# MFCC front end, attention and top-two routed expert feed-forward over sixteen clips

A Trainium2 kernel in raw Bass, and a series of changes to it. Each change is traced through the code, then its result is given.

The kernel runs a spectral front end per clip, then attention over 12 heads in three groups of four, then a gated feed-forward over eight routed experts and one shared part. Five instruction streams are written by hand, and semaphores whose counts are functions of the batch `b` order them. PE cycles score tiles through three two-bank PSUM slots: `A` tiles feed the row maxima on the vector engine, `B` tiles feed the exponentials on the scalar engine, and `F` and `P` tiles prepare the feed-forward and a later batch. PV outputs collect in a fourth slot, banks 6 and 7, which the feed-forward also uses. The sync queue stores and reloads the operand stacks through DRAM and writes the result, while Pool adds residuals and computes the routing.

## The inputs

The reference program's inputs, by name, type and shape:

~~~text
x: float32 [16, 120000]
L0_tok_mel_filters: float32 [40, 51]
L0_tok_dct: float32 [13, 40]
L0_tok_w_proj: float32 [13, 192]
L0_tok_b_proj: float32 [192]
L0_attn_U_Q: float32 [96, 192]
L0_attn_V_Q: float32 [192, 96]
L0_attn_U_K: float32 [96, 192]
L0_attn_V_K: float32 [192, 96]
L0_attn_U_V: float32 [96, 192]
L0_attn_V_V: float32 [192, 96]
L0_attn_bias_q: float32 [192]
L0_attn_bias_k: float32 [192]
L0_attn_bias_v: float32 [192]
L0_attn_M_U: float32 [16, 64]
L0_attn_M_V: float32 [64, 16]
L0_ffn_gate_w: float32 [8, 192]
L0_ffn_gate_b: float32 [8]
L0_ffn_W1: float32 [8, 192, 192]
L0_ffn_B1: float32 [8, 192]
L0_ffn_W3: float32 [8, 192, 192]
L0_ffn_B3: float32 [8, 192]
L0_ffn_W2: float32 [8, 96, 192]
L0_ffn_B2: float32 [8, 192]
L0_ffn_Ws1: float32 [192, 192]
L0_ffn_Bs1: float32 [192]
L0_ffn_Ws3: float32 [192, 192]
L0_ffn_Bs3: float32 [192]
L0_ffn_Ws2: float32 [96, 192]
L0_ffn_Bs2: float32 [192]
~~~

## The kernel

This version passes the check below. Parts that the changes do not touch are left out, as marked.

~~~python
import concourse.bass as bass
from concourse import mybir
from contextlib import ExitStack
import itertools
B, T = 16, 120000
FRAME, STEP = 100, 160
NF = 1 + (T - FRAME) // STEP
BINS = FRAME // 2 + 1
NMEL, NMFCC = 40, 13
E, R, RM = 192, 96, 64
H, D = 12, 16
HG, G3 = 4, 3
TP, J = 125, 6
HC = 375
NX, I = 8, 96
NE1 = NX + 1
NFF = NE1 * I
CH = (NFF + 127) // 128
U = 2 * CH
ALPHA, LIMIT, EPS = 1.702, 7.0, 1e-5
XS = 1024.0
SLOTS = 6
QPARTS = ((0, 3, 0), (3, 2, 1), (5, 1, 2))
KPARTS = ((0, 3), (3, 2), (5, 1))
KROWS = SLOTS * D
MROWS = 3
TILES = HG * J
LEAD = TILES + 8
NPAIR = B * G3 * TILES
PV_COLS = ((0, 188), (188, 375), (375, 563), (563, 750))
PV_FROM = HG + 1
PV_LAST = range(len(PV_COLS) * (J - 1), len(PV_COLS) * J)
TURN_O = 3
MT_AT = 18
NPRE, NPREP = 9, 3
PRE_AFTER = {2: (0, 1), 6: (2,), 8: (3,), 10: (4,), 12: (5,), 15: (6,), 17: (7,), 19: (8,)}
PRE_RESTS = {k + 1: tiles[0] - 2 for k, tiles in PRE_AFTER.items() if 2 <= tiles[0] < 6}
PREP_AFTER = {12: (0, 1), 15: (2,)}
def schedule(prep=False, pre=None, a_tiles=TILES):
    tiles = []
    for k in range(TILES):
        tiles.append(("A", k) if k < a_tiles else ("M", k) if k == MT_AT and a_tiles > 15 else None)
        tiles.append(("B", k))
        if prep:
            tiles += [("F", i) for i in PREP_AFTER.get(k, ())]
        if pre is not None:
            tiles += [("P", i, pre) for i in PRE_AFTER.get(k, ())]
    assert len(tiles) % 3 == 0
    return tiles
def first_schedule():
    tiles = [("P", i, 0) for i in range(NPRE)]
    tiles += [("P", i, 1) for i in range(NPRE)]
    tiles += [("A", n - LEAD) for n in range(LEAD)] + [None]
    assert len(tiles) % 3 == 0
    return tiles
# ... lines 56 to 58 left out
    def begin(self, m):
        self.m, self.k = m, 0
# ... lines 61 to 64 left out
    def end(self):
        assert self.per == self.k, (self.per, self.k)
def build(nc, x, melT, dct, w_proj, b_proj, vqT, uqh, vkT, uk, vvT, uv, bqh, bk, bv, muT, mv, gwT, gb,
          w1, b1, w3, b3, w2, b2, dft, ident, tri4, tri8, sel, out):
    fp32, bf16, fp16, i32 = mybir.dt.float32, mybir.dt.bfloat16, mybir.dt.float16, mybir.dt.int32
    ALU, ACT, AX = mybir.AluOpType, mybir.ActivationFunctionType, mybir.AxisListType
    ctx = ExitStack()
    with ctx:
        def sb(name, shape, dt):
            return ctx.enter_context(nc.sbuf_tensor(name, shape, dt))
        def sem(name):
            return ctx.enter_context(nc.semaphore(name))
        h0_dram = nc.dram_tensor("h0_scratch", (B, TP, J * E), fp32, kind="Internal").ap()
        qk_dram = nc.dram_tensor("qk_scratch", (B, 2, 3, E, NF), bf16, kind="Internal").ap()
        v_dram = nc.dram_tensor("v_scratch", (B, TP, J * H * 32), fp32, kind="Internal").ap()
# ... lines 80 to 100 left out
        V = sb("V", [TP, G3, J, HG, 32], fp32)
        vtmp = sb("vtmp", [TP, J, H, 32], fp32)
        OT = sb("OT", [128, NF], fp32)
# ... lines 104 to 181 left out
        ps = ctx.enter_context(nc.psum_tensor("ps", [128, 8, 512], fp32))
        def slot(s, rows=128, n=HC):
            return ps[0:rows, 2 * s:2 * s + 2, 0:n]
# ... lines 185 to 187 left out
        setup_amax, scales_ready, ch_pool = sem("setup_amax"), sem("scales_ready"), sem("ch_pool")
        fr_loaded = [sem(f"fr_loaded{i}") for i in range(4)]
        fr_turned, frT_ready, dft_done, power_ready = sem("fr_turned"), sem("frT_ready"), sem("dft_done"), sem("power_ready")
        mel_done, log_ready, h0_done, h0_copied = sem("mel_done"), sem("log_ready"), sem("h0_done"), sem("h0_copied")
        h0_stored = [sem(f"h0_stored{i}") for i in range(2)]
        hp_loaded, ha_loaded = sem("hp_loaded"), sem("ha_loaded")
        var1_ready, rstd1_ready, ln1_ready, x_turned = sem("var1_ready"), sem("rstd1_ready"), sem("ln1_ready"), sem("x_turned")
        xA_ready, xB_ready, proj_done, part1_ready = sem("xA_ready"), sem("xB_ready"), sem("proj_done"), sem("part1_ready")
        raw_ready, rest_ready, part2_ready, parts_ready = sem("raw_ready"), sem("rest_ready"), sem("part2_ready"), sem("parts_ready")
        parts_stored, v_ready, v_stored = sem("parts_stored"), sem("v_ready"), sem("v_stored")
        v_loaded = [sem(f"v_loaded{g}") for g in range(G3)]
        stacks_loaded = [sem(f"stacks_loaded{g}") for g in range(G3)]
        maxrows_loaded = [sem(f"maxrows_loaded{g}") for g in range(G3)]
# ... lines 201 to 212 left out
        def wait(eng, s, value):
            if not isinstance(value, int) or value > 0:
                eng.wait_ge(s, value)
        MUL, ADD, SUB, MAX, MIN = ALU.mult, ALU.add, ALU.subtract, ALU.max, ALU.min
# ... lines 217 to 242 left out
            m = b + tile[2]
            if k < 2:
                return (xA_ready, xB_ready)[k], m + 1
            return (raw_ready, 4 * m + k - 1) if k < 6 else (v_ready, 3 * m + k - 5)
        PLAIN, FIRST = schedule(), first_schedule()
        SECTIONS = (schedule(prep=True), PLAIN, schedule(pre=2))
        LAST_A = NPAIR - LEAD - (NPAIR - 2 * TILES)
        def in_slot(tiles):
            return [(tile, p % 3) for p, tile in enumerate(tiles) if tile is not None]
        block = ctx.enter_context(nc.Block())
        @block.sync
        def _(sp):
            for dst, src in tok_loads:
                sp.dma_start(dst, src).then_inc(tok_loaded, 16)
            def load_frames(b, q):
                src = x[bass.ds(b, 1), :].rearrange("o (p j s) -> (o p) j s", p=TP, j=J)[:, :, 0:FRAME]
                sp.dma_start(frames[:, q], src).then_inc(fr_loaded[q], 16)
            def store_h0(b, q):
                sp.wait_ge(h0_copied, b + 1)
                dst = h0_dram[bass.ds(b, 1)].rearrange("o p e -> (o p) e")
                sp.dma_start(dst, h0t[:, q % 2, :]).then_inc(h0_stored[q % 2], 16)
            for q in range(4):
                load_frames(q, q)
            for dst, src in late_loads:
                sp.dma_start(dst, src).then_inc(late_loaded, 16)
            for q in range(4):
                store_h0(q, q)
                load_frames(q + 4, q)
# ... lines 271 to 282 left out
            def load_hP(m):
                wait(sp, x_turned, 2 * m)
                sp.dma_start(hP, h0_row(m)).then_inc(hp_loaded, 16)
            def load_hA(m):
# ... lines 287 to 289 left out
            def store_parts(m):
                sp.wait_ge(parts_ready, 4 * (m + 1))
                for t in range(4):
                    rows = 128 if t % 2 == 0 else E - 128
                    r0 = 128 * (t % 2)
                    dst = qk_dram[bass.ds(m, 1), t // 2, :, r0:r0 + rows, :].rearrange("o c f t -> (o f) c t")
                    sp.dma_start(dst, parts[0:rows, t]).then_inc(parts_stored, 16)
            def store_v(m):
                sp.wait_ge(v_ready, 3 * (m + 1))
                dst = v_dram[bass.ds(m, 1)].rearrange("o p c -> (o p) c")
                sp.dma_start(dst, vtmp[:].rearrange("p j h c -> p (j h c)")).then_inc(v_stored, 16)
            def load_stacks(m, g):
                free_at = None if isinstance(m, int) and m == 0 else sp.snap(72 * m + 24 * g - 48)
                used_at = None if isinstance(m, int) and m == 0 else sp.snap(18 * m + 6 * g - 12)
                if g == 0:
                    sp.wait_ge(parts_stored, 64 * (m + 1))
                if free_at is not None:
                    sp.wait_ge(b_done, free_at)
                h0 = g * HG * D
                for s0, n, part in QPARTS:
                    for s in range(s0, s0 + n):
                        src = qk_dram[bass.ds(m, 1), 0, part, h0:h0 + HG * D, :].rearrange("o (h d) t -> (o d) h t", h=HG)
                        sp.dma_start(qs[16 * s:16 * s + 16, g, :].rearrange("p (h t) -> p h t", h=HG), src).then_inc(stacks_loaded[g], 16)
                for s0, n in KPARTS:
                    for s in range(s0, s0 + n):
                        src = qk_dram[bass.ds(m, 1), 1, s - s0, h0:h0 + HG * D, :].rearrange("o (h d) t -> (o d) h t", h=HG)
                        sp.dma_start(ks[16 * s:16 * s + 16, g, :].rearrange("p (h t) -> p h t", h=HG), src).then_inc(stacks_loaded[g], 16)
                if g == 0:
                    sp.wait_ge(v_stored, 16 * (m + 1))
                if used_at is not None:
                    sp.wait_ge(pv_done, used_at)
                src = v_dram[bass.ds(m, 1)].rearrange("o p (j c) -> (o p) j c", j=J)[:, :, 128 * g:128 * g + 128]
                sp.dma_start(V[:, g].rearrange("p j h c -> p j (h c)"), src).then_inc(v_loaded[g], 16)
            def load_maxrows(m, g):
                sp.wait_ge(mT_ready, 3 * m + g + 1)
                for c in range(3):
                    dst = qs[KROWS + c:KROWS + c + 1, g, :].rearrange("o (r t) -> o r t", r=TILES)
                    sp.dma_start(dst, mTs[TILES * c:TILES * c + TILES, :]).then_inc(maxrows_loaded[g], 16)
            def store_y(m):
                for n in range(2):
                    sp.wait_ge(y_added, 2 * m + n + 1)
                    dst = out[bass.ds(m, 1)].rearrange("o (p j) e -> (o p) j e", j=J)[:, 3 * n:3 * n + 3, :]
                    sp.dma_start(dst, hB[:, 3 * n:3 * n + 3, :]).then_inc(y_stored, 16)
            def body(b, do_ffn=True, do_pre=True, more=True, nxt=True):
                if do_ffn:
                    load_hA(b)
                load_maxrows(b, 1)
                if nxt:
                    load_stacks(b + 1, 0)
                if do_ffn:
                    store_y(b - 1)
                load_maxrows(b, 2)
                if nxt:
                    load_stacks(b + 1, 1)
                if do_pre and more:
                    load_hP(b + 3)
                if nxt:
                    load_maxrows(b + 1, 0)
                if do_pre:
                    store_parts(b + 2)
                    store_v(b + 2)
                if nxt:
                    load_stacks(b + 1, 2)
# ... lines 353 to 358 left out
                load_stacks(0, g)
            load_hP(2)
            load_maxrows(0, 0)
            store_parts(1)
            store_v(1)
            body(0, do_ffn=False)
            with sp.Fori(1, B - 3) as b:
                body(b)
            body(B - 3, more=False)
            body(B - 2, do_pre=False)
            body(B - 1, do_pre=False, nxt=False)
            store_y(B - 1)
            sp.wait_ge(y_stored, 32 * B)
        @block.gpsimd
        def _(pool):
            def load_w(n):
                _, w, rem = wloads[n]
                for r in range(2):
                    src = w[128:E, :] if rem else w[64 * r:64 * r + 64, :]
                    pool.dma_start(wst[n % 2][64 * r:64 * r + 64, :], src).then_inc(w_loaded[n % 2], 16)
            load_w(0)
            load_w(1)
# ... lines 381 to 385 left out
            nc.gpsimd.memset(cw[:], 0.0).then_inc(setup_pool, 1)
            pool.wait_ge(setup_pool, 1)
            nc.gpsimd.memset(vtmp[:, :, :, D:D + 1].rearrange("p j h o -> p (j h) o"), 1.0)
            nc.gpsimd.memset(cw[:, :, NX:NX + 1], 1.0).then_inc(setup_pool, 1)
            for n in range(2, 6):
                pool.wait_ge(w_seen, n - 1)
                load_w(n)
            pool.wait_ge(setup_amax, 1)
            nc.gpsimd.partition_all_reduce(wsc[:, 0:2], wmx[:, 0:2], 128, bass.bass_isa.ReduceOp.max).then_inc(setup_pool, 1)
            P_ = nc.gpsimd
# ... lines 396 to 400 left out
            def add_attention(b, g):
                pool.wait_ge(norm_done, 3 * b + g + 1)
                if g == 0:
                    pool.wait_ge(ha_loaded, 16 * (b + 1))
                v = hA[:, :, 64 * g:64 * g + 64]
                P_.tensor_tensor(v, v, onrm[:].rearrange("p (j h) d -> p j (h d)", j=J), op=ADD).then_inc(h_added, 1)
            def ffn_norm(m):
                pool.wait_ge(var2_ready, m + 1)
                P_.tensor_tensor(rstd[:, 1, :], ve[:], neghalf[:], op=ALU.pow).then_inc(pow2_done, 1)
                pool.wait_ge(pow2_done, m + 1)
                P_.tensor_tensor(nmr[:], nmean[:], rstd[:, 1, :], op=MUL).then_inc(rstd2_ready, 1)
                wait(pool, y_stored, 32 * m)
                take_wait()
                P_.tensor_copy(hB, hA).then_inc(hA_free, 1)
            def pre_norm(m):
                pool.wait_ge(var1_ready, m + 1)
                chw.begin(m)
                chw.link(P_.tensor_tensor(rstd[:, 0, :], ve[:], neghalf[:], op=ALU.pow))
                chw.end()
                take_wait()
                for j in range(J):
                    ins = P_.tensor_scalar(hP[:, j, :], hP[:, j, :], mvr[:, j, 0:1], rstd[:, 0, j:j + 1], SUB, MUL)
                ins.then_inc(ln1_ready, 1)
            def third_parts(m):
                for t in range(4):
                    rows = 128 if t % 2 == 0 else E - 128
                    pool.wait_ge(part2_ready, 4 * m + t + 1)
                    P_.tensor_tensor(parts[0:rows, t, 2, :], rest[0:rows, t % 2, :], parts[0:rows, t, 1, :], op=SUB).then_inc(parts_ready, 1)
            def fold(dst, src, n):
# ... lines 430 to 433 left out
            def ranks(s, n, tri, dst):
                L = chr_.link
# ... lines 436 to 447 left out
            def route(m):
                L = chr_.link
# ... lines 450 to 468 left out
                L(P_.tensor_scalar(rank[:], rank[:], 2.0, None, ALU.is_lt))
                wait(pool, comb_turned, m)
                L(P_.tensor_tensor(cw[:, :, 0:NX], sc[:], rank[:], op=MUL))
                c_ = cw[:, :, 0:NE1]
# ... lines 473 to 482 left out
                chr_.end()
            pool.wait_ge(scales_ready, 1)
            ch = Chain(pool, ch_pool, 8)
            for n in range(4, 8):
                which, _, rem = wloads[n]
                hi, lo = (wBh, wBl) if rem else (wAh, wAl)
                w = wst[n % 2]
                pool.wait_ge(w_loaded[n % 2], 32 * (n // 2 + 1))
                if n == 5:
                    pre_norm(0)
# ... lines 493 to 495 left out
                if n < 6:
                    pool.wait_ge(w_split, n - 3)
                    load_w(n + 2)
            def body(b, do_ffn=True, do_pre=True):
                if do_ffn:
                    add_attention(b - 1, 2)
                    ffn_norm(b - 1)
                    route(b - 1)
                add_attention(b, 0)
                if do_pre:
                    pre_norm(b + 2)
                add_attention(b, 1)
                if do_pre:
                    third_parts(b + 2)
            pre_norm(1)
            third_parts(0)
            third_parts(1)
            body(0, do_ffn=False)
            with pool.Fori(1, B - 2) as b:
                body(b)
            body(B - 2, do_pre=False)
            body(B - 1, do_pre=False)
            add_attention(B - 1, 2)
            ffn_norm(B - 1)
            route(B - 1)
        @block.scalar
        def _(act):
            def halves(t):
                return t.rearrange("p (n c) -> p n c", n=2)
            for dst, src in const_loads:
                act.dma_start(dst, src).then_inc(const_loaded, 16)
            act.wait_ge(setup_dve, 1)
            def square(b):
                act.wait_ge(dft_done, b + 1)
                if not isinstance(b, int):
                    act.wait_ge(mel_done, b)
# ... lines 532 to 542 left out
            def pre_tile(m, i, s):
                if i < 2:
                    act.wait_ge(x_turned, 2 * m + i + 1)
                    if i == 0:
                        wait(act, proj_done, 7 * m)
# ... lines 548 to 560 left out
                else:
# ... lines 562 to 565 left out
                    src = ps[0:TP, 2 * s, 0:2 * E].rearrange("p (j h d) -> p j h d", j=2, h=H)
                    nc.scalar.activation(vtmp[:, 2 * q:2 * q + 2, :, 0:D], src, ACT.Copy).then_inc(v_ready, 1)
            def second_part(m, t):
                rows = 128 if t % 2 == 0 else E - 128
                act.wait_ge(rest_ready, 4 * m + t + 1)
                nc.scalar.activation(parts[0:rows, t, 1, :], rest[0:rows, t % 2, :], ACT.Copy).then_inc(part2_ready, 1)
            def prep_tile(m, i, s):
                act.wait_ge(x2_turned, 2 * m + i + 1)
                raw, hi = ((xA, x2Ah), (xB, x2B))[i]
                if i == 0:
                    wait(act, h3_done, U * m)
                nc.scalar.activation(halves(raw[:]), slot(s), ACT.Copy).then_inc(x2raw_ready, 1)
                act.wait_ge(x2raw_ready, 2 * m + i + 1)
                nc.scalar.activation(hi[:], raw[:], ACT.Copy).then_inc(x2hi_ready, 1)
            def ffn_apply(m, step):
                if step == 0:
                    act.wait_ge(rstd2_ready, m + 1)
                for j in range(3 * step, 3 * step + 3):
                    ins = nc.scalar.activation(hn2[:, j, 0:E], hA[:, j, :], ACT.Identity, bias=nmr[:, j:j + 1], scale=rstd[:, 1, j:j + 1])
                if step == 1:
                    ins.then_inc(ch_dup, 1)
                    act.wait_ge(ch_dup, m + 1)
                    nc.scalar.activation(hn2[:, :, E:256], hn2[:, :, 128:E], ACT.Copy).then_inc(ln2_ready, 1)
            def gate_exp(m):
                act.wait_ge(logits_ready, m + 1)
                nc.scalar.activation(sc[:], lg[:], ACT.Exp).then_inc(gexp_ready, 1)
            def copy_outputs(b, g):
                act.wait_ge(pv_done, 18 * b + 6 * g + 6)
                wait(act, o_turned, 3 * b + g)
                nc.scalar.activation(halves(OT[:]), slot(3), ACT.Copy).then_inc(o_copied, 1)
            def att(b, g, tiles, before=None, hold=False):
                for tile, s in in_slot(tiles):
                    k = tile[1]
                    if ("F", 0) in tiles and tile[0] == "B":
                        if k in (10, 11):
                            ffn_apply(b - 1, k - 10)
                        if k == 17:
                            gate_exp(b - 1)
                    if tile[0] == "P":
                        pre_tile(b + tile[2], k, s)
                        if 3 <= k < 7:
                            second_part(b + tile[2], k - 3)
                    if tile[0] == "F" and k < 2:
                        prep_tile(b - 1, k, s)
                    if tile[0] != "B":
                        continue
                    i, h = k // HG, k % HG
                    act.wait_ge(b_done, 72 * b + 24 * g + k + 1)
                    wait(act, pv_done, 18 * b + 6 * g + i - 1)
                    nc.scalar.activation(halves(probs[:, i % 2, h, :]), slot(s, TP), ACT.Exp).then_inc(exp_done, 1)
                    if k == 1 and before is not None:
                        copy_outputs(*before)
                if not hold:
                    copy_outputs(b, g)
            def ffn(m, outputs=None):
                for u in range(U):
                    c = u % CH
                    rows = min(128, NFF - 128 * c)
                    act.wait_ge(h1_done, U * m + u + 1)
                    if u >= 2:
                        act.wait_ge(hh_ready, U * m + u - 1)
                    for s in range(2):
                        ins = nc.scalar.activation(h1s[0:rows, u % 2, s, :], ps[0:rows, s, 0:HC], ACT.Identity,
                                                   bias=fb[0:rows, 2, s * CH + c:s * CH + c + 1], scale=wsc[0:rows, 8:9])
                    ins.then_inc(h1_copied, 1)
                    if u == 0 and outputs is not None:
                        copy_outputs(*outputs)
                    if u == 2:
                        act.wait_ge(comb_turned, m + 1)
                        wait(act, comb_spread, U * m)
                        nc.scalar.activation(halves(cTb[:]), slot(3, 4 * NE1), ACT.Copy)
                        wait(act, w2_done, U * m)
                        nc.scalar.activation(halves(cT[:]), slot(3, NE1), ACT.Copy).then_inc(combT_ready, 1)
                    act.wait_ge(xg_ready, U * m + u + 1)
                    nc.scalar.activation(th[0:rows, :], xg[0:rows, :], ACT.Tanh, scale=ALPHA / 2).then_inc(tanh_ready, 1)
            def body(b, sections=SECTIONS):
                first, last = isinstance(b, int) and b == 0, isinstance(b, int) and b == B - 1
                att(b, 0, sections[0], None if first else (b - 1, 2), hold=not first)
                if not first:
                    ffn(b - 1, (b, 0))
                att(b, 1, sections[1], hold=True)
                att(b, 2, sections[2], (b, 1), hold=not last)
            for tile, s in in_slot(FIRST):
                if tile[0] == "P":
                    pre_tile(tile[2], tile[1], s)
                    if 3 <= tile[1] < 7:
                        second_part(tile[2], tile[1] - 3)
            body(0, (PLAIN, PLAIN, SECTIONS[2]))
            with act.Fori(1, B - 2) as b:
                body(b)
            body(B - 2, (SECTIONS[0], PLAIN, PLAIN))
            body(B - 1, (SECTIONS[0], schedule(a_tiles=LAST_A), schedule(a_tiles=0)))
            for step in range(2):
                ffn_apply(B - 1, step)
            for i in range(2):
                prep_tile(B - 1, i, i)
            gate_exp(B - 1)
            ffn(B - 1)
        @block.vector
        def _(dve):
            V_ = nc.vector
            su = Chain(dve, ch_setup, 0)
            V_.memset(logm[32:64, :], 1.0)
            su.link(V_.memset(lneps[:], 1e-6))
            V_.memset(ks[KROWS:KROWS + 32, :, :].rearrange("p g c -> p (g c)"), 1.0)
            def setup_copy(n, dst, rows, cols, scale=1.0):
                dve.wait_ge(setup_pe, n)
                V_.tensor_scalar(dst, ps[0:rows, 7, 0:cols], scale, None, MUL).then_inc(setup_copied, 1)
            setups = [(wc[0:NMEL, :], NMEL, E), (mm_s, D, D, float(D) ** -0.5), (uq2, R, E), (wq[64:65, 1, :], 1, E)]
            for w in (wq, wk, wv):
                setups += [(w[:, 0, :], 128, E), (w[0:64, 1, :], 64, E)]
            dve.wait_ge(tok_loaded, 16 * len(tok_loads))
            V_.tensor_copy(idb[:], idf[:]).then_inc(setup_dve, 1)
            setup_copy(1, *setups[0])
            def largest(k):
                dve.wait_ge(w_loaded[k % 2], 32 * (k // 2 + 1))
                V_.tensor_reduce(wmx[:, 4 + k:5 + k], wst[k % 2], axis=AX.X, op=MAX, apply_absolute_value=True).then_inc(w_seen, 1)
            def largest_all():
                dve.wait_ge(w_seen, 4)
                dve.wait_ge(late_loaded, 16 * len(late_loads))
                V_.tensor_reduce(wmx[:, 0:1], wmx[:, 4:8], axis=AX.X, op=MAX)
                V_.tensor_reduce(wmx[:, 1:2], gstage, axis=AX.X, op=MAX, apply_absolute_value=True).then_inc(setup_amax, 1)
            def scales():
                dve.wait_ge(setup_pool, 3)
# ... lines 690 to 713 left out
            chp, cha, chn, chf, chl = (Chain(dve, s, n) for s, n in (
                (ch_pre, 2), (ch_att, 3), (ch_norm, 1), (ch_ffn, 1 + 3 * U), (ch_ln2, 2)))
            def ln_stats(src, j0, n):
                for j in range(j0, j0 + n):
                    ins = V_.bn_stats(st[:, j, :], src[:, j, :])
                return ins
# ... lines 720 to 726 left out
            def pre_norm(m, step):
                if step == 0:
                    chp.begin(m)
                    dve.wait_ge(hp_loaded, 16 * (m + 1))
                if step < 3:
                    ins = ln_stats(hP, 2 * step, 2)
                    if step == 2:
                        chp.link(ins)
                if step == 3:
                    ln_var(chp, 1.0, var1_ready)
                    chp.end()
# ... lines 738 to 776 left out
            def copy_mT(G, s, a, before):
# ... lines 778 to 780 left out
                if before is not None:
                    dve.wait_ge(*before)
                V_.tensor_copy(mTs[:], ps[0:3 * TILES, 2 * s + 1, 384:384 + 63].bitcast(bf16)[:, 0:TP]).then_inc(mT_ready, 1)
            def norm(b, g, step):
                G = 3 * b + g
# ... lines 786 to 797 left out
            def ffn_norm(m, step):
                if step == 0:
                    chl.begin(m)
                    dve.wait_ge(h_added, 3 * m + 3)
                if step < 3:
                    ins = ln_stats(hA, 2 * step, 2)
                    if step == 2:
                        chl.link(ins)
                if step == 3:
                    dve.wait_ge(ln1_ready, min(m + 3, B) if isinstance(m, int) else m + 3)
                    ln_var(chl, XS ** -2, var2_ready)
                    chl.end()
            def ffn_low(m, i):
                dve.wait_ge(x2hi_ready, 2 * m + i + 1)
                if i == 0:
                    V_.tensor_tensor(x2Al[:], xA[:], x2Ah[:], op=SUB).then_inc(x2lo_ready, 1)
                else:
                    V_.tensor_tensor(x2B[64:128, :], xB[64:128, :], x2B[64:128, :], op=SUB).then_inc(x2lo_ready, 1)
# ... lines 816 to 823 left out
            def att(b, g, tiles, pre=False):
                before = None if (isinstance(b, int) and b == 0 and g == 0) else (b, g - 1) if g > 0 else (b - 1, 2)
                for tile, s in in_slot(tiles):
                    kind, k = tile[0], tile[1]
                    if k == MT_AT and kind in "AM":
                        copy_mT(3 * b + g + 1, s, 72 * b + 24 * g + k + LEAD if kind == "A" else None,
                                (maxrows_loaded[g], 48 * (b + 1)))
                    if kind == "A":
                        amax(72 * b + 24 * g + k + LEAD, s, (k + LEAD) % TILES)
                        if k == 15:
                            max_parts(3 * b + g + 1)
                    if kind == "F" and k == 2:
                        ffn_logits(b - 1, s)
                    if kind == "B":
                        if before is not None and k == 4:
                            norm(*before, 0)
                            norm(*before, 1)
                        if ("F", 0) in tiles:
                            if 5 <= k < 9:
                                ffn_norm(b - 1, k - 5)
                            if k in (13, 14):
                                ffn_low(b - 1, k - 13)
                        if pre and 6 <= k < 10:
                            pre_norm(b + 2, k - 6)
                        t = PRE_RESTS.get(k)
                        if ("P", 0, 2) in tiles and t is not None:
                            pre_rest(b + 2, t)
            def swiglu(m, u):
# ... lines 852 to 876 left out
            def add_y(m, n):
# ... lines 878 to 880 left out
                V_.tensor_tensor(v, ps[0:TP, 5:8, 0:E], v, op=ADD).then_inc(y_added, 1)
            def ffn(m):
                for u in range(U):
                    if u == CH + 3:
                        add_y(m, 0)
                    swiglu(m, u)
                    if u >= 2:
                        weigh(m, u - 2)
                    gate_product(m, u)
                weigh(m, U - 2)
                weigh(m, U - 1)
                add_y(m, 1)
                chf.end()
            def body(b, sections=SECTIONS):
                att(b, 0, sections[0])
                if not (isinstance(b, int) and b == 0):
                    ffn(b - 1)
                att(b, 1, sections[1], pre=("P", 0, 2) in sections[2])
                att(b, 2, sections[2])
            for tile, s in in_slot(FIRST):
                kind, k = tile[0], tile[1]
                if kind == "A":
                    n = k + LEAD
                    if n == TILES + 2:
# ... lines 905 to 908 left out
                if kind == "P" and 3 <= k < 7:
                    pre_rest(tile[2], k - 3)
                if kind == "P" and k == 2 and tile[2] == 0:
                    for step in range(4):
                        pre_norm(1, step)
            body(0, (PLAIN, PLAIN, SECTIONS[2]))
            with dve.Fori(1, B - 2) as b:
                body(b)
            body(B - 2, (SECTIONS[0], PLAIN, PLAIN))
            body(B - 1, (SECTIONS[0], schedule(a_tiles=LAST_A), schedule(a_tiles=0)))
            for step in range(2):
                norm(B - 1, 2, step)
            for step in range(4):
# ... lines 922 to 927 left out
        def _(pe):
            def mm(o, l, r, start=True, stop=True):
                return nc.tensor.matmul(o, l, r, start=start, stop=stop)
            def b7(rows, c0, c1):
                return ps[0:rows, 7, c0:c1]
            pe.wait_ge(tok_loaded, 16 * len(tok_loads))
            mm(b7(NMEL, 0, E), dct_s, wp_s).then_inc(setup_pe, 1)
            def setup_product(n):
# ... lines 936 to 951 left out
            def halves(s, rows, l, r):
                for q in range(2):
                    ins = mm(slot(s, rows)[:, q, :], l, r[:, HC * q:HC * q + HC])
                return ins
# ... lines 956 to 1024 left out
            def prep_tile(m, i, s):
                if i < 2:
                    if i == 0:
                        pe.wait_ge(ln2_ready, m + 1)
                    turn(hn2, 128 * i, 128, s).then_inc(x2_turned, 1)
                else:
                    pe.wait_ge(x2hi_ready, 2 * m + 2)
                    pe.wait_ge(x2lo_ready, 2 * m + 2)
                    for j in range(J):
                        c = slice(TP * j, TP * j + TP)
                        o = ps[0:TP, 2 * s, NX * j:NX * j + NX]
                        mm(o, x2Ah[:, c], gwh[:, 0, :], True, False)
                        mm(o, x2Ah[:, c], gwl[:, 0, :], False, False)
                        mm(o, x2Al[:, c], gwh[:, 0, :], False, False)
                        mm(o, x2B[:, c], gwh[:, 1, :], False, False)
                        ins = mm(o, x2B[:, c], gwl[:, 1, :], False, True)
                    ins.then_inc(gate_done, 1)
# ... lines 1042 to 1047 left out
            def b_tile(g, k, s):
                i, h = k // HG, k % HG
                K = KROWS + MROWS
# ... lines 1051 to 1054 left out
            def turn_maxima(G, s):
                pe.wait_ge(mparts_ready, G + 1)
                nc.tensor.transpose(ps[0:3 * TILES, 2 * s + 1, 384:384 + 63].bitcast(bf16)[:, 0:TP],
                                    mpart[:].rearrange("p c r -> p (c r)"), idb[0:TP, 0:TP]).then_inc(max_turned, 1)
# ... lines 1059 to 1071 left out
            def turn_outputs(G):
# ... lines 1073 to 1075 left out
                ins.then_inc(o_turned, 1)
            def slot_read(tiles, p, b, g, before):
                while p >= 3:
                    p -= 3
                    if tiles[p] is not None:
                        return wait(pe, *tile_read(tiles[p], b, g))
                if before is not None:
                    tiles, b, g = before
                    return slot_read(tiles, len(tiles) + p, b, g, None)
            def pv_parts(b, g, parts):
                for n in parts:
                    pv(b, g, n // len(PV_COLS), n % len(PV_COLS))
            def att(b, g, tiles, before, tail=None, pending=None, hold=False):
                first = isinstance(b, int) and b == 0 and g == 0
                for p, tile in enumerate(tiles):
                    if tile is None:
                        continue
                    kind, k, s = tile[0], tile[1], p % 3
                    slot_read(tiles, p, b, g, before)
                    if k == MT_AT and kind in "AM":
                        turn_maxima(3 * b + g + 1, s)
                    if kind == "A":
                        gn, n = (g + 1 + (k + 8) // TILES) % 3, (k + LEAD) % TILES
                        if n == 0:
                            pe.wait_ge(stacks_loaded[gn], 192 * (b + 1 + (1 if g + 2 > 2 else 0)))
                        a_tile(gn, n, s)
                    if kind == "P":
                        pre_tile(b + tile[2], k, s)
                    if kind == "F":
                        prep_tile(b - 1, k, s)
                    if kind == "B":
                        if k == 0:
                            pe.wait_ge(maxrows_loaded[g], 48 * (b + 1))
                        b_tile(g, k, s)
                        if k == TURN_O and not first:
                            turn_outputs(3 * b + g - 1)
                    if pending is not None and kind in "AB" and k < 2:
                        if ("A", k) in tiles:
                            pv_parts(*pending, (PV_LAST[2 * k + (kind == "B")],))
                        elif kind == "B":
                            pv_parts(*pending, PV_LAST[2 * k:2 * k + 2])
                    if kind == ("A" if ("A", k) in tiles else "B") and k > PV_FROM:
                        if k == PV_FROM + 1:
                            pv_parts(b, g, (0,))
                        pv_parts(b, g, (k - PV_FROM,))
                    if tail is not None and k == 0:
                        ffn_tail(tail, 0 if kind == "A" else 1)
                pv_parts(b, g, range(TILES - PV_FROM, PV_LAST[0]))
                if not hold:
                    pv_parts(b, g, PV_LAST)
            def first_product(m, u, which, s):
                n, c = u // CH, u % CH
                rows = min(128, NFF - 128 * c)
                t = slice(HC * n, HC * n + HC)
                for q in range(2):
                    f = slice(NFF * q + 128 * c, NFF * q + 128 * c + rows)
                    o = slot(s, rows)[:, q, :]
                    mm(o, wAh[:, which, f], x2Ah[:, t], True, False)
                    mm(o, wAl[:, which, f], x2Ah[:, t], False, False)
                    mm(o, wAh[:, which, f], x2Al[:, t], False, False)
                    mm(o, wBh[:, which, f], x2B[:, t], False, False)
                    ins = mm(o, wBl[:, which, f], x2B[:, t], False, True)
                return ins
# ... lines 1139 to 1153 left out
                        t = slice(HC * n + TP * jj, HC * n + TP * jj + TP)
                        mm(ps[0:TP, 5 + jj, 0:E], cT[:, t], b2s[:], True, False)
                pe.wait_ge(g_ready, U * m + u + 1)
                for jj in range(3):
                    ins = mm(ps[0:TP, 5 + jj, 0:E], gg[0:rows, u % 3, TP * jj:TP * jj + TP], w2s[0:rows, c, :], False, c == CH - 1)
                ins.then_inc(w2_done, 1)
            def ffn(m, before=None):
                for u in range(U):
                    if u > 0:
                        pe.wait_ge(h1_copied, U * m + u)
                    elif before is not None:
                        slot_read(before[0], len(before[0]), before[1], before[2], None)
                    first_product(m, u, 0, 0).then_inc(h1_done, 1)
                    if u == 0 and before is not None:
                        slot_read(before[0], len(before[0]) + 1, before[1], before[2], None)
                    if u == 2 and before is not None:
                        pe.wait_ge(o_copied, 3 * before[1] + before[2] + 1)
                    if u == 2:
                        pe.wait_ge(comb_ready, m + 1)
                        for j in range(J):
                            ins = nc.tensor.transpose(ps[0:72, 6 + j // 3, TP * (j % 3):TP * (j % 3) + TP], cw[:, j, :], idf[0:TP, 0:TP])
                        ins.then_inc(comb_turned, 1)
                    if u > 0:
                        pe.wait_ge(hh_ready, U * m + u)
                    first_product(m, u, 1, 1).then_inc(h3_done, 1)
                    if u == 0 and before is not None:
                        pv_parts(before[1], before[2], PV_LAST)
                    if u >= 2:
                        spread(m, u - 2)
                    if u >= 3:
                        second_product(m, u - 3)
            def ffn_tail(m, step):
                if step == 0:
                    spread(m, U - 2)
                    second_product(m, U - 3)
                else:
                    spread(m, U - 1)
                    second_product(m, U - 2)
                    second_product(m, U - 1)
                    pe.wait_ge(y_added, 2 * m + 2)
            def body(b, sections=SECTIONS, before=None):
                before0 = before if before is not None else (SECTIONS[2], b - 1, 2)
                first, last = isinstance(b, int) and b == 0, isinstance(b, int) and b == B - 1
                att(b, 0, sections[0], before0, pending=None if first else (b - 1, 2), hold=not first)
                if first:
                    att(b, 1, sections[1], (sections[0], b, 0), hold=True)
                else:
                    ffn(b - 1, (sections[0], b, 0))
                    pe.wait_ge(h1_copied, U * b)
                    pe.wait_ge(hh_ready, U * b)
                    att(b, 1, sections[1], None, tail=b - 1, hold=True)
                att(b, 2, sections[2], (sections[1], b, 1), pending=(b, 1), hold=not last)
            for p, tile in enumerate(FIRST):
                if tile is None:
                    continue
                slot_read(FIRST, p, 0, 0, None)
                if tile[0] == "P":
                    pre_tile(tile[2], tile[1], p % 3)
                else:
                    n = tile[1] + LEAD
                    if n % TILES == 0:
                        pe.wait_ge(stacks_loaded[n // TILES], 192)
                    if n == TILES + 2:
                        turn_maxima(0, p % 3)
                    a_tile(n // TILES, n % TILES, p % 3)
            body(0, (PLAIN, PLAIN, SECTIONS[2]), (FIRST, 0, 0))
            with pe.Fori(1, B - 2) as b:
                body(b)
            body(B - 2, (SECTIONS[0], PLAIN, PLAIN))
            body(B - 1, (SECTIONS[0], schedule(a_tiles=LAST_A), schedule(a_tiles=0)), (PLAIN, B - 2, 2))
            pe.wait_ge(exp_done, NPAIR)
            turn_outputs(3 * B - 1)
            pe.wait_ge(norm_done, 3 * B)
            for i in range(NPREP):
                prep_tile(B - 1, i, i)
            ffn(B - 1)
            ffn_tail(B - 1, 0)
            ffn_tail(B - 1, 1)
ROUTE_OPS = 34
def kernel(**inputs):
    import numpy as np
    import concourse.bacc as bacc
# ... lines 1236 to 1273 left out
    for name, v in arrays.items():
        v = np.ascontiguousarray(v)
        fed["in_" + name] = v
        aps[name] = nc.dram_tensor("in_" + name, v.shape, mybir.dt.from_np(v.dtype), kind="ExternalInput").ap()
    aps["out"] = nc.dram_tensor("out", (B, NF, E), mybir.dt.float32, kind="ExternalOutput").ap()
# ... lines 1279 to 1281 left out
~~~

## The check

Each version is built for the chip and then run in the instruction-level simulator with its race detector on. The run must end, and the outputs must be finite and agree with the reference within bounds. A version can fail by a data race (a PSUM bank conflict among them), a semaphore race, a deadlock, NaN or inf, wrong values, a read of memory that it has not written, or a refusal by the build. The simulator fills memory that was never written with NaN and refuses most reads of bytes that still belong to an earlier tile.

## Change 1, to the kernel above

~~~diff
--- before.py
+++ after.py
@@ -35,7 +35,7 @@
 NPRE, NPREP = 9, 3
 PRE_AFTER = {2: (0, 1), 6: (2,), 8: (3,), 10: (4,), 12: (5,), 15: (6,), 17: (7,), 19: (8,)}
 PRE_RESTS = {k + 1: tiles[0] - 2 for k, tiles in PRE_AFTER.items() if 2 <= tiles[0] < 6}
-PREP_AFTER = {12: (0, 1), 15: (2,)}
+PREP_AFTER = {14: (0, 1), 19: (2,)}
 def schedule(prep=False, pre=None, a_tiles=TILES):
     tiles = []
     for k in range(TILES):
@@ -336,11 +336,11 @@
                 load_maxrows(b, 1)
                 if nxt:
                     load_stacks(b + 1, 0)
-                if do_ffn:
-                    store_y(b - 1)
                 load_maxrows(b, 2)
                 if nxt:
                     load_stacks(b + 1, 1)
+                if do_ffn:
+                    store_y(b - 1)
                 if do_pre and more:
                     load_hP(b + 3)
                 if nxt:
@@ -597,9 +597,9 @@
                 for tile, s in in_slot(tiles):
                     k = tile[1]
                     if ("F", 0) in tiles and tile[0] == "B":
-                        if k in (10, 11):
-                            ffn_apply(b - 1, k - 10)
-                        if k == 17:
+                        if k in (11, 12):
+                            ffn_apply(b - 1, k - 11)
+                        if k == 21:
                             gate_exp(b - 1)
                     if tile[0] == "P":
                         pre_tile(b + tile[2], k, s)
@@ -640,11 +640,11 @@
                     nc.scalar.activation(th[0:rows, :], xg[0:rows, :], ACT.Tanh, scale=ALPHA / 2).then_inc(tanh_ready, 1)
             def body(b, sections=SECTIONS):
                 first, last = isinstance(b, int) and b == 0, isinstance(b, int) and b == B - 1
-                att(b, 0, sections[0], None if first else (b - 1, 2), hold=not first)
+                att(b, 0, sections[0], None if first else (b - 1, 2), hold=True)
+                att(b, 1, sections[1], (b, 0), hold=not first)
                 if not first:
-                    ffn(b - 1, (b, 0))
-                att(b, 1, sections[1], hold=True)
-                att(b, 2, sections[2], (b, 1), hold=not last)
+                    ffn(b - 1, (b, 1))
+                att(b, 2, sections[2], hold=not last)
             for tile, s in in_slot(FIRST):
                 if tile[0] == "P":
                     pre_tile(tile[2], tile[1], s)
@@ -841,8 +841,8 @@
                         if ("F", 0) in tiles:
                             if 5 <= k < 9:
                                 ffn_norm(b - 1, k - 5)
-                            if k in (13, 14):
-                                ffn_low(b - 1, k - 13)
+                            if k in (15, 16):
+                                ffn_low(b - 1, k - 15)
                         if pre and 6 <= k < 10:
                             pre_norm(b + 2, k - 6)
                         t = PRE_RESTS.get(k)
@@ -893,9 +893,9 @@
                 chf.end()
             def body(b, sections=SECTIONS):
                 att(b, 0, sections[0])
+                att(b, 1, sections[1], pre=("P", 0, 2) in sections[2])
                 if not (isinstance(b, int) and b == 0):
                     ffn(b - 1)
-                att(b, 1, sections[1], pre=("P", 0, 2) in sections[2])
                 att(b, 2, sections[2])
             for tile, s in in_slot(FIRST):
                 kind, k = tile[0], tile[1]
@@ -1118,7 +1118,9 @@
                         if k == PV_FROM + 1:
                             pv_parts(b, g, (0,))
                         pv_parts(b, g, (k - PV_FROM,))
-                    if tail is not None and k == 0:
+                    if tail is not None and k == 0 and kind in "AB":
+                        if ("A", 0) not in tiles:
+                            ffn_tail(tail, 0)
                         ffn_tail(tail, 0 if kind == "A" else 1)
                 pv_parts(b, g, range(TILES - PV_FROM, PV_LAST[0]))
                 if not hold:
@@ -1194,15 +1196,15 @@
             def body(b, sections=SECTIONS, before=None):
                 before0 = before if before is not None else (SECTIONS[2], b - 1, 2)
                 first, last = isinstance(b, int) and b == 0, isinstance(b, int) and b == B - 1
-                att(b, 0, sections[0], before0, pending=None if first else (b - 1, 2), hold=not first)
+                att(b, 0, sections[0], before0, pending=None if first else (b - 1, 2), hold=True)
+                att(b, 1, sections[1], (sections[0], b, 0), pending=(b, 0), hold=not first)
                 if first:
-                    att(b, 1, sections[1], (sections[0], b, 0), hold=True)
+                    att(b, 2, sections[2], (sections[1], b, 1), hold=True)
                 else:
-                    ffn(b - 1, (sections[0], b, 0))
+                    ffn(b - 1, (sections[1], b, 1))
                     pe.wait_ge(h1_copied, U * b)
                     pe.wait_ge(hh_ready, U * b)
-                    att(b, 1, sections[1], None, tail=b - 1, hold=True)
-                att(b, 2, sections[2], (sections[1], b, 1), pending=(b, 1), hold=not last)
+                    att(b, 2, sections[2], None, tail=b - 1, hold=not last)
             for p, tile in enumerate(FIRST):
                 if tile is None:
                     continue
~~~

The change runs `ffn(b - 1)` after `att(b, 1)` instead of after `att(b, 0)`, and shifts its preparation steps, `store_y`, held PV parts and `ffn_tail` to match. Two things are to be checked: whether every wait in the sync `body` is met without work that needs a later entry of that queue, and whether `ffn_tail` is done with its PSUM banks before `att(b, 2)` writes them, also with `a_tiles=0`.

In the sync `body`, `load_stacks(b + 1, 0)` waits for `pv_done` 18b + 6, whose held parts PE issues in the first four tiles of `att(b, 1)`. `load_maxrows(b, 2)` waits for `mT_ready` 3b + 3, made by vector in `att(b, 1)`, ahead of `ffn(b - 1)`. `load_stacks(b + 1, 1)` waits for `pv_done` 18b + 12, whose last parts PE issues at `u == 0` of `ffn`, or at the end of `att(0, 1)` for `b` = 0. `store_y(b - 1)` needs `y_added` 2b, hence `ffn_tail`, which finishes at B 0 of `att(b, 2)` behind `maxrows_loaded[2]`. Those rows are already issued, so no wait needs a later entry.

`second_product` writes banks 5 to 7. A 0 and B 0 of `att(b, 2)` use banks 0 to 3, released by the waits on `h1_copied` and `hh_ready` at 14b. Step 1 ends on `pe.wait_ge(y_added, 2 * m + 2)`, before A 1 takes banks 4 and 5. PV parts start only where `k > PV_FROM`.

With `a_tiles=0`, position 0 is `None`. B 0 runs both steps, because `("A", 0) not in tiles`, and slot 2 is first written by B 2.

Verdict: it passes the check.

Result: the version passed the check.

## Change 2, on top of change 1

~~~diff
--- before.py
+++ after.py
@@ -191,7 +191,7 @@
         mel_done, log_ready, h0_done, h0_copied = sem("mel_done"), sem("log_ready"), sem("h0_done"), sem("h0_copied")
         h0_stored = [sem(f"h0_stored{i}") for i in range(2)]
         hp_loaded, ha_loaded = sem("hp_loaded"), sem("ha_loaded")
-        var1_ready, rstd1_ready, ln1_ready, x_turned = sem("var1_ready"), sem("rstd1_ready"), sem("ln1_ready"), sem("x_turned")
+        var1_ready, ln1_ready, x_turned = sem("var1_ready"), sem("ln1_ready"), sem("x_turned")
         xA_ready, xB_ready, proj_done, part1_ready = sem("xA_ready"), sem("xB_ready"), sem("proj_done"), sem("part1_ready")
         raw_ready, rest_ready, part2_ready, parts_ready = sem("raw_ready"), sem("rest_ready"), sem("part2_ready"), sem("parts_ready")
         parts_stored, v_ready, v_stored = sem("parts_stored"), sem("v_ready"), sem("v_stored")
@@ -246,7 +246,7 @@
             return (raw_ready, 4 * m + k - 1) if k < 6 else (v_ready, 3 * m + k - 5)
         PLAIN, FIRST = schedule(), first_schedule()
         SECTIONS = (schedule(prep=True), PLAIN, schedule(pre=2))
-        LAST_A = NPAIR - LEAD - (NPAIR - 2 * TILES)
+        LAST_A = 2 * TILES - LEAD
         def in_slot(tiles):
             return [(tile, p % 3) for p, tile in enumerate(tiles) if tile is not None]
         block = ctx.enter_context(nc.Block())
@@ -362,7 +362,8 @@
             store_parts(1)
             store_v(1)
             body(0, do_ffn=False)
-            with sp.Fori(1, B - 3) as b:
+            body(1)
+            with sp.Fori(2, B - 3) as b:
                 body(b)
             body(B - 3, more=False)
             body(B - 2, do_pre=False)
@@ -511,7 +512,8 @@
             third_parts(0)
             third_parts(1)
             body(0, do_ffn=False)
-            with pool.Fori(1, B - 2) as b:
+            body(1)
+            with pool.Fori(2, B - 2) as b:
                 body(b)
             body(B - 2, do_pre=False)
             body(B - 1, do_pre=False)
@@ -630,7 +632,7 @@
                     ins.then_inc(h1_copied, 1)
                     if u == 0 and outputs is not None:
                         copy_outputs(*outputs)
-                    if u == 2:
+                    if u == 1:
                         act.wait_ge(comb_turned, m + 1)
                         wait(act, comb_spread, U * m)
                         nc.scalar.activation(halves(cTb[:]), slot(3, 4 * NE1), ACT.Copy)
@@ -651,7 +653,8 @@
                     if 3 <= tile[1] < 7:
                         second_part(tile[2], tile[1] - 3)
             body(0, (PLAIN, PLAIN, SECTIONS[2]))
-            with act.Fori(1, B - 2) as b:
+            body(1)
+            with act.Fori(2, B - 2) as b:
                 body(b)
             body(B - 2, (SECTIONS[0], PLAIN, PLAIN))
             body(B - 1, (SECTIONS[0], schedule(a_tiles=LAST_A), schedule(a_tiles=0)))
@@ -912,7 +915,8 @@
                     for step in range(4):
                         pre_norm(1, step)
             body(0, (PLAIN, PLAIN, SECTIONS[2]))
-            with dve.Fori(1, B - 2) as b:
+            body(1)
+            with dve.Fori(2, B - 2) as b:
                 body(b)
             body(B - 2, (SECTIONS[0], PLAIN, PLAIN))
             body(B - 1, (SECTIONS[0], schedule(a_tiles=LAST_A), schedule(a_tiles=0)))
@@ -1168,9 +1172,9 @@
                     first_product(m, u, 0, 0).then_inc(h1_done, 1)
                     if u == 0 and before is not None:
                         slot_read(before[0], len(before[0]) + 1, before[1], before[2], None)
-                    if u == 2 and before is not None:
+                    if u == 1 and before is not None:
                         pe.wait_ge(o_copied, 3 * before[1] + before[2] + 1)
-                    if u == 2:
+                    if u == 1:
                         pe.wait_ge(comb_ready, m + 1)
                         for j in range(J):
                             ins = nc.tensor.transpose(ps[0:72, 6 + j // 3, TP * (j % 3):TP * (j % 3) + TP], cw[:, j, :], idf[0:TP, 0:TP])
@@ -1219,7 +1223,8 @@
                         turn_maxima(0, p % 3)
                     a_tile(n // TILES, n % TILES, p % 3)
             body(0, (PLAIN, PLAIN, SECTIONS[2]), (FIRST, 0, 0))
-            with pe.Fori(1, B - 2) as b:
+            body(1)
+            with pe.Fori(2, B - 2) as b:
                 body(b)
             body(B - 2, (SECTIONS[0], PLAIN, PLAIN))
             body(B - 1, (SECTIONS[0], schedule(a_tiles=LAST_A), schedule(a_tiles=0)), (PLAIN, B - 2, 2))
~~~

The change peels `body(1)` out of each engine's loop, moves the `cw` transposes and their copies from `u == 2` to `u == 1`, drops `rstd1_ready` and rewrites `LAST_A`. Two things are to be checked: whether `comb_ready` and `o_copied` can reach their counts while PE waits at `u == 1`, and whether the peeled `body(1)` and the loops from 2 give every semaphore the same counts on all engines.

At `u == 0` PE issues both first products and then `pv_parts(before[1], before[2], PV_LAST)`. Scalar at its own `u == 0` adds to `h1_copied` and runs `copy_outputs(b, 1)`. That waits for `pv_done` 18b + 12, met by those parts, and `o_turned` 3b + 1, met by `turn_outputs` at B 3 of `att(b, 1)`. The copy brings `o_copied` to 3b + 2, the count PE wants. Pool runs `route(b - 1)` ahead of `add_attention(b, 0)`, and `gate_exp(b - 1)` stands at `k == 21` of `att(b, 0)`. So `comb_ready` b needs nothing behind PE's wait.

Four engines now run batches 0, 1, 2 to 13, 14, 15; sync runs 0, 1, 2 to 12, 13, 14, 15. Each makes sixteen trips, with counts computed from `b`. For the integer 1, `first` is false, `min(m + 3, B)` is 3, equal to `m + 3`, and waits for `U * m` = 0 are skipped where a register wait for 0 passes at once. `LAST_A` is 2 · 24 - 32 = 16, and 1152 - 32 - (1152 - 48) was also 16.

Verdict: it passes the check.

Result: the version passed the check.

## Change 3, on top of change 1

~~~diff
--- before.py
+++ after.py
@@ -35,7 +35,7 @@
 NPRE, NPREP = 9, 3
 PRE_AFTER = {2: (0, 1), 6: (2,), 8: (3,), 10: (4,), 12: (5,), 15: (6,), 17: (7,), 19: (8,)}
 PRE_RESTS = {k + 1: tiles[0] - 2 for k, tiles in PRE_AFTER.items() if 2 <= tiles[0] < 6}
-PREP_AFTER = {14: (0, 1), 19: (2,)}
+PREP_AFTER = {12: (0, 1), 15: (2,)}
 def schedule(prep=False, pre=None, a_tiles=TILES):
     tiles = []
     for k in range(TILES):
~~~

The change sets `PREP_AFTER` to place the `F` tiles 0 and 1 after tile 12 and `F` tile 2 after tile 15, leaving every other step where it is. Two things are to be checked: whether both `ffn_low` steps precede `ffn_logits` in the vector engine's order, and whether both `ffn_apply` steps precede `prep_tile` in the scalar engine's order.

`schedule(prep=True)` now emits A 15, B 15, F 2, A 16, B 16 in that order. Vector still has `if k in (15, 16):`, so its stream holds `ffn_low(b - 1, 0)` at B 15, `ffn_logits(b - 1, s)` at F 2, and `ffn_low(b - 1, 1)` at B 16. The second low part stands behind the logits.

`ffn_logits` takes the slot that PE's `prep_tile(m, 2, s)` fills, complete only at `ins.then_inc(gate_done, 1)`. PE reaches those matmuls only past `pe.wait_ge(x2lo_ready, 2 * m + 2)`. In the first trip, `b` = 1 and `m` = 0: the wait wants 2 and only one `ffn_low` has run, so the count is 1. The Trainium skill, page "PSUM — Partial Sum Buffer", states that the VectorE queue is strict FIFO, so B 16 cannot pass F 2. PE waits for `x2lo_ready` 2, and vector waits for `gate_done` 1.

On scalar, `ffn_apply` runs at B 11 and B 12, and F 0 and F 1 follow B 12. That order holds; the circle between PE and vector stops the kernel.

Verdict: it deadlocks.

Result: the version deadlocked.

~~~text
DeadlockException: Deadlock detected!
simulate(): machine quiescent with 44 timeline(s) still parked — deadlock:
  core 0 I-11360: parked on DeviceAcquire { device: Engine { engine: Pool, component: WAIT_STAGE }, role: OTHER, parts: DeviceParts { mask: 65535, mode: 0 } }
  core 0 I-11378: parked on DeviceAcquire { device: Engine { engine: DVE, component: WAIT_STAGE }, role: OTHER, parts: DeviceParts { mask: 65535, mode: 0 } }
  core 0 I-1837: parked on SemWait { wait: SyncWait { sync_type: semaphore, id: 156, ant_name: Some("b_done"), wait_mode: sem_ge_reg, wait_value: None, wait_reg: Some("Activation_tmp_1833") }, receive_overhead_ns: 4 }
[cut]
~~~

## Change 4, on top of change 2

~~~diff
--- before.py
+++ after.py
@@ -896,9 +896,9 @@
                 chf.end()
             def body(b, sections=SECTIONS):
                 att(b, 0, sections[0])
-                att(b, 1, sections[1], pre=("P", 0, 2) in sections[2])
                 if not (isinstance(b, int) and b == 0):
                     ffn(b - 1)
+                att(b, 1, sections[1], pre=("P", 0, 2) in sections[2])
                 att(b, 2, sections[2])
             for tile, s in in_slot(FIRST):
                 kind, k = tile[0], tile[1]
@@ -915,8 +915,7 @@
                     for step in range(4):
                         pre_norm(1, step)
             body(0, (PLAIN, PLAIN, SECTIONS[2]))
-            body(1)
-            with dve.Fori(2, B - 2) as b:
+            with dve.Fori(1, B - 2) as b:
                 body(b)
             body(B - 2, (SECTIONS[0], PLAIN, PLAIN))
             body(B - 1, (SECTIONS[0], schedule(a_tiles=LAST_A), schedule(a_tiles=0)))
~~~

The change puts the vector engine's `ffn(b - 1)` between `att(b, 0)` and `att(b, 1)`, and folds its peeled `body(1)` into a loop from 1. Two things are to be checked: whether the vector loop from 1 keeps the counts of the engines that peel `body(1)`, and whether PE and scalar can supply what `ffn(b - 1)` waits for before the vector engine runs `att(b, 1)`.

The vector loop now covers batches 1 to 13, the set that `body(1)` and a loop from 2 cover on Pool, scalar and PE; sync reaches 13 with `body(B - 3, more=False)`. Indices such as `72 * b + 24 * g + k + LEAD` take the same values from the register. The totals agree; only the order inside a trip differs.

At `b` = 1 vector leaves `att(1, 0)` and enters `ffn(0)`. `swiglu(0, 0)` takes the gate and up products of unit 0, and PE signals the second of them with `first_product(m, u, 1, 1).then_inc(h3_done, 1)`. PE's order is `att(1, 0)`, `att(1, 1)`, `ffn(0)`, so it must first finish `att(1, 1)`.

There A 0, B 0 and A 1 fill slots 0, 1 and 2. B 1 is position 3, so `slot_read` resolves to position 0, tile A 0 in slot 0. Its reader is `amax` number 72 + 24 + 0 + 32 = 128, in vector's `att(1, 1)`, queued behind `ffn(0)`. PE at B 1 waits for that `amax`; vector waits for `h3_done` 1, which PE gives only after `att(1, 1)`. The circle is closed and neither engine can move.

Verdict: it deadlocks.

Result: the version deadlocked.

~~~text
DeadlockException: Deadlock detected!
simulate(): machine quiescent with 40 timeline(s) still parked — deadlock:
  core 0 I-1985: parked on SemWait { wait: SyncWait { sync_type: semaphore, id: 155, ant_name: Some("b_done"), wait_mode: sem_ge_imm, wait_value: Some(98), wait_reg: None }, receive_overhead_ns: 4 }
  core 0 I-322: parked on SemWait { wait: SyncWait { sync_type: semaphore, id: 157, ant_name: Some("pv_done"), wait_mode: sem_ge_imm, wait_value: Some(24), wait_reg: None }, receive_overhead_ns: 0 }
  core 0 I-4372: parked on SemWait { wait: SyncWait { sync_type: semaphore, id: 181, ant_name: Some("h3_done"), wait_mode: sem_ge_reg, wait_value: None, wait_reg: Some("DVE_tmp_4369") }, receive_overhead_ns: 11 }
[cut]
~~~

## Change 5, on top of change 2

~~~diff
--- before.py
+++ after.py
@@ -252,8 +252,6 @@
         block = ctx.enter_context(nc.Block())
         @block.sync
         def _(sp):
-            for dst, src in tok_loads:
-                sp.dma_start(dst, src).then_inc(tok_loaded, 16)
             def load_frames(b, q):
                 src = x[bass.ds(b, 1), :].rearrange("o (p j s) -> (o p) j s", p=TP, j=J)[:, :, 0:FRAME]
                 sp.dma_start(frames[:, q], src).then_inc(fr_loaded[q], 16)
@@ -261,7 +259,10 @@
                 sp.wait_ge(h0_copied, b + 1)
                 dst = h0_dram[bass.ds(b, 1)].rearrange("o p e -> (o p) e")
                 sp.dma_start(dst, h0t[:, q % 2, :]).then_inc(h0_stored[q % 2], 16)
-            for q in range(4):
+            load_frames(0, 0)
+            for dst, src in tok_loads[:3]:
+                sp.dma_start(dst, src).then_inc(tok_loaded, 16)
+            for q in range(1, 4):
                 load_frames(q, q)
             for dst, src in late_loads:
                 sp.dma_start(dst, src).then_inc(late_loaded, 16)
@@ -524,6 +525,8 @@
         def _(act):
             def halves(t):
                 return t.rearrange("p (n c) -> p n c", n=2)
+            for dst, src in tok_loads[3:]:
+                act.dma_start(dst, src).then_inc(tok_loaded, 16)
             for dst, src in const_loads:
                 act.dma_start(dst, src).then_inc(const_loaded, 16)
             act.wait_ge(setup_dve, 1)
@@ -619,7 +622,7 @@
                         copy_outputs(*before)
                 if not hold:
                     copy_outputs(b, g)
-            def ffn(m, outputs=None):
+            def ffn(m, outputs=None, turn_at=1):
                 for u in range(U):
                     c = u % CH
                     rows = min(128, NFF - 128 * c)
@@ -632,7 +635,7 @@
                     ins.then_inc(h1_copied, 1)
                     if u == 0 and outputs is not None:
                         copy_outputs(*outputs)
-                    if u == 1:
+                    if u == turn_at:
                         act.wait_ge(comb_turned, m + 1)
                         wait(act, comb_spread, U * m)
                         nc.scalar.activation(halves(cTb[:]), slot(3, 4 * NE1), ACT.Copy)
@@ -663,7 +666,7 @@
             for i in range(2):
                 prep_tile(B - 1, i, i)
             gate_exp(B - 1)
-            ffn(B - 1)
+            ffn(B - 1, turn_at=2)
         @block.vector
         def _(dve):
             V_ = nc.vector
@@ -1163,7 +1166,7 @@
                 for jj in range(3):
                     ins = mm(ps[0:TP, 5 + jj, 0:E], gg[0:rows, u % 3, TP * jj:TP * jj + TP], w2s[0:rows, c, :], False, c == CH - 1)
                 ins.then_inc(w2_done, 1)
-            def ffn(m, before=None):
+            def ffn(m, before=None, turn_at=1):
                 for u in range(U):
                     if u > 0:
                         pe.wait_ge(h1_copied, U * m + u)
@@ -1174,7 +1177,7 @@
                         slot_read(before[0], len(before[0]) + 1, before[1], before[2], None)
                     if u == 1 and before is not None:
                         pe.wait_ge(o_copied, 3 * before[1] + before[2] + 1)
-                    if u == 1:
+                    if u == turn_at:
                         pe.wait_ge(comb_ready, m + 1)
                         for j in range(J):
                             ins = nc.tensor.transpose(ps[0:72, 6 + j // 3, TP * (j % 3):TP * (j % 3) + TP], cw[:, j, :], idf[0:TP, 0:TP])
@@ -1233,7 +1236,7 @@
             pe.wait_ge(norm_done, 3 * B)
             for i in range(NPREP):
                 prep_tile(B - 1, i, i)
-            ffn(B - 1)
+            ffn(B - 1, turn_at=2)
             ffn_tail(B - 1, 0)
             ffn_tail(B - 1, 1)
 ROUTE_OPS = 34
~~~

The change splits `tok_loads` between the sync and scalar queues, issues `load_frames(0, 0)` first, and gives `ffn` a `turn_at` argument that is 2 for the last batch. Two things are to be checked: whether every reader of a `tok_loads` destination waits for the full `tok_loaded` count from both queues, and whether the last `ffn` has `combT_ready` signalled before PE needs `cT` and `cTb`.

`tok_loads[:3]` on sync and `tok_loads[3:]` on scalar issue each entry once, and each adds 16 to `tok_loaded`. Vector, after its memsets, and PE, as its first step, wait for `16 * len(tok_loads)`, the sum over both queues. The Trainium skill, page "DMA: Bandwidth & Descriptors", states that only a transfer's full 16 means its data has landed, and the sum needs every 16. Scalar's computation stands behind `setup_dve`, and Pool's printed reads behind `setup_amax`, both given after vector's wait. Neither queue waits before these issues, and `load_frames(0, 0)` keeps its own `fr_loaded[0]`.

For the last batch `m` is 15 and `U` is 14. At `u == 2` PE needs `h1_copied` 212, from scalar's `u == 1`. It issues `first_product`, making `h1_done` 213, then waits for `comb_ready` 16 and transposes, ahead of its `hh_ready` wait. Scalar at `u == 2` needs `h1_done` 213 and `hh_ready` 211, then `comb_turned` 16. It fills `cTb` and `cT` and signals `combT_ready` before its `xg_ready` wait. PE calls `spread(15, 0)` behind the transposes, and `second_product(15, 0)`, which uses `cT`, at `u` = 3. All other calls default to 1 on both engines.

Verdict: it passes the check.

Result: the version passed the check.

## Change 6, on top of change 1

~~~diff
--- before.py
+++ after.py
@@ -630,7 +630,7 @@
                     ins.then_inc(h1_copied, 1)
                     if u == 0 and outputs is not None:
                         copy_outputs(*outputs)
-                    if u == 2:
+                    if u == 1:
                         act.wait_ge(comb_turned, m + 1)
                         wait(act, comb_spread, U * m)
                         nc.scalar.activation(halves(cTb[:]), slot(3, 4 * NE1), ACT.Copy)
@@ -1168,9 +1168,9 @@
                     first_product(m, u, 0, 0).then_inc(h1_done, 1)
                     if u == 0 and before is not None:
                         slot_read(before[0], len(before[0]) + 1, before[1], before[2], None)
-                    if u == 2 and before is not None:
+                    if u == 1 and before is not None:
                         pe.wait_ge(o_copied, 3 * before[1] + before[2] + 1)
-                    if u == 2:
+                    if u == 1:
                         pe.wait_ge(comb_ready, m + 1)
                         for j in range(J):
                             ins = nc.tensor.transpose(ps[0:72, 6 + j // 3, TP * (j % 3):TP * (j % 3) + TP], cw[:, j, :], idf[0:TP, 0:TP])
~~~

The change moves the `cw` transposes on PE, and the scalar copies into `cTb` and `cT`, from step `u == 2` of `ffn` to `u == 1`. Two things are to be checked: whether the held PV outputs have left slot 3 before the transposes write it, and whether the scalar wait on `comb_turned` at `u == 1` is met without any later scalar instruction.

The transposes write `ps[0:72, 6 + j // 3, ...]`, banks 6 and 7, which are slot 3. PE issues the held parts of `(b, 1)` into it at `u == 0`, and scalar's `copy_outputs(b, 1)`, also at `u == 0`, takes slot 3 to `OT` and brings `o_copied` to 3b + 2. PE's moved wait, `3 * before[1] + before[2] + 1` with `before` ending in `b, 1`, is 3b + 2 and precedes the transposes. In the last call `before` is `None`. There `pe.wait_ge(norm_done, 3 * B)` already covers `norm(15, 2)`, which works on what `copy_outputs(15, 2)` took out of slot 3.

Ahead of `comb_turned` m + 1, PE needs `h1_copied` 14m + 1 and `o_copied`, both from scalar's `u == 0`, and `comb_ready` m + 1. Pool's `route(m)` follows scalar's `gate_exp(m)`, which stands in `att(b, 0)` or, for the last batch, just before `ffn(B - 1)`. Scalar's Tanh for unit 0 needs products that PE issued at `u == 0`. `comb_spread` and `w2_done` at 14m belong to the preceding batch, whose tail PE finished earlier. No later scalar instruction is involved.

Verdict: it passes the check.

Result: the version passed the check.
